# A change to a kernel

A Trainium2 kernel in raw Bass. Each change is traced through the code before it is run; then its result is given, and at the end why.

## The inputs

The reference program's inputs, by name, type and shape:

~~~text
x: float32 [1, 2048, 256]
ctx_1024: float32 [1, 1601, 256]
g_xattn: float32 [1]
g_ffn: float32 [1]
L0_xattn_Wq: float32 [256, 32]
L0_xattn_bq: float32 [32]
L0_xattn_Wk: float32 [256, 32]
L0_xattn_bk: float32 [32]
L0_xattn_Wv: float32 [256, 32]
L0_xattn_bv: float32 [32]
L0_xattn_Wo: float32 [32, 256]
L0_xattn_bo: float32 [256]
L0_ffn_router_w: float32 [256, 8]
L0_ffn_router_b: float32 [8]
L0_ffn_w1: float32 [8, 256, 1024]
L0_ffn_b1: float32 [8, 1024]
L0_ffn_w2: float32 [8, 1024, 256]
L0_ffn_b2: float32 [8, 256]
~~~

## The kernel

This version passes the check below. Parts that the changes do not touch are left out, as marked.

~~~python
from contextlib import ExitStack
import numpy as np
import concourse.bass as bass
from concourse import mybir
F32 = mybir.dt.float32
F32R = mybir.dt.float32r
BF16 = mybir.dt.bfloat16
U16 = mybir.dt.uint16
I32 = mybir.dt.int32
U32 = mybir.dt.uint32
ALU = mybir.AluOpType
ACT = mybir.ActivationFunctionType
AX = mybir.AxisListType
P = 128
S = 2048
D = 256
KEYS = 1601
NH = 8
HD = 4
# ... lines 20 to 25 left out
NC = 4
CT = QT // NC
CW = CT * P
NKT = -(-KEYS // P)
FULLKT = KEYS // P
KREST = KEYS - FULLKT * P
HG = 4
NG = NH // HG
KB = [(0, 512), (512, 512), (1024, 512), (1536, KREST)]
NKB = len(KB) * NG
MAXW = 401
MAXSTEP = 400
QUARTERS = 4
UQ = 2
UW = UQ * P
PARTS = CT // UQ
PER_CHUNK = NG * PARTS
# ... lines 43 to 46 left out
ROW_V = 28
KROW_M = 24
# ... lines 49 to 54 left out
KD = D // P
NF = FF // P
UP_BANKS = (3, 4, 7)
NT = TOPK // P
# ... lines 59 to 66 left out
C_ID, C_LOW, C_GRP = 0, 128, 256
C_MASK = 384
C_HEAD = 389
C_PT = 391
C_ONE = C_PT + 2 * QT
C_ALL = C_ONE + 128
C_IOTA = C_ALL
C_END = C_IOTA + P
# ... lines 75 to 96 left out
def build(nc, x, ctxt, g_x, g_f, Wq, bq, Wk, bk, Wv, bv, Wo, bo, rw, rb, w1, b1, w2, b2, cf, cdigits, out, x2d):
# ... lines 98 to 105 left out
    with es:
        def sb(name, shape, dt=F32):
            return es.enter_context(nc.sbuf_tensor(name, shape, dt))
        def sem(name):
            return es.enter_context(nc.semaphore(name))
        cst = sb("cst", [P, C_END])
        digits = sb("digits", [P, STEPS, WAYS - 1, E])
        ident = cst[:, C_ID:C_ID + P]
        ident_bf = sb("ident_bf", [P, P], BF16)
# ... lines 115 to 130 left out
        def ar(name, shape, dt=F32):
            return arena.enter_context(nc.sbuf_tensor(name, shape, dt))
        kpad = ar("kpad", [P, NG, 2, KEYS], BF16)
        vp = ar("vp", [P, NKT, NG, HG, 32])
        qrows = ar("qrows", [P, NG, S], BF16)
        xs = ar("xs", [P, QT, D])
# ... lines 137 to 162 stand in the diff
        rw_pad = ar("rw_pad", [P, KD, 32])
# ... lines 164 to 176 left out
        with nc.sbuf_tensor("ctx_sb", [P, NKT, D], F32) as ctx_sb, nc.sbuf_tensor("ctxT", [P, KD, KEYS], F32) as ctxT:
# ... lines 178 to 204 left out
        rest = sb("rest", [P, 2, QT, E])
# ... lines 206 to 221 left out
        idx_get = sb("idx_get", [P, NT], U32)
# ... lines 223 to 246 stand in the diff
        s_sc, s_ex, s_pv, s_o = sem("scores"), sem("probs_ready"), sem("pv_done"), sem("o_taken")
        s_S, s_rec, s_on = sem("o_transposed"), sem("rowsum_inverse"), sem("o_normalised")
        s_N, s_Nt = sem("o_back"), sem("o_back_taken")
        s_wt = sem("wo_scaled")
        s_W, s_x1, s_X, s_Xt, s_R, s_lg = [sem(n) for n in ("wo_done", "x1_ready", "x2_transposed", "x2T_taken", "router_done", "logits")]
        s_out1, s_x2st = sem("x1_stored"), sem("x2_stored")
        s_b1p, s_b1t = sem("b1_transposed"), sem("b1_ready")
        s_dve = sem("vector_chain")
# ... lines 255 to 272 left out
        def at_least(eng, s, n):
            if isinstance(n, int) and n <= 0:
                return
            eng.wait_ge(s, n)
        def apart(eng, s, n):
            at_least(eng, s, n)
            if not isinstance(n, int):
                eng.nop(nofuse=True)
        def unit(u):
            c, r = divmod(u, PER_CHUNK)
            return c, r // PARTS, r % PARTS, r
# ... lines 284 to 293 left out
        def band(p):
# ... lines 295 to 301 stand in the diff
        def part_of(c, half):
# ... lines 303 to 310 left out
        def xn_at(c):
            return XN_FIRST if c == 0 else XN_LATER
        def values_at(u, kt):
# ... lines 314 to 342 stand in the diff
                sp.dma_start(ctx_sb[:, 4 * j:4 * j + 4, :], ctx_v[:, 4 * j:4 * j + 4, :]).then_inc(s_ctx[j], 16)
                if j == 0:
                    sp.dma_start(xs[:, 0:CT, :], x_v[:, 0:CT, :]).then_inc(s_x[0], 16)
            sp.dma_start(ctx_sb[0:KREST, FULLKT, :], ctxt[0, FULLKT * P:KEYS, :]).then_inc(s_ctx[3], 16)
# ... lines 347 to 378 left out
            for e in range(1, E):
# ... lines 380 to 384 left out
                for half in range(2):
                    n = PAIRS * (e - 1) + 2 * half + 2
                    sp.wait_ge(s_w2h, n)
                    sp.wait_ge(s_w2l, n)
                    load_w2(e, half)
            sp.wait_ge(s_out1, 16 * (NC + 1))
            sp.wait_ge(s_x2st, 16 * (NC + 2))
            sp.wait_ge(s_put, 16 * NT * E)
# ... lines 393 to 404 stand in the diff
                nc.gpsimd.tensor_scalar(rs, mv, EPS, None, ALU.add).then_inc(s_ve, 1)
# ... lines 406 to 417 left out
            def add_bo(c):
                apart(pool, s_xn, c + 1)
                nc.gpsimd.tensor_tensor(xs[:, bass.ts(c, CT), :], xs[:, bass.ts(c, CT), :],
                                        bob[:, :].unsqueeze(1).to_broadcast([P, CT, D]), ALU.add).then_inc(s_xb, 1)
            def add_wo(c):
                pool.wait_ge(s_xb, c + 1)
# ... lines 424 to 437 stand in the diff
            pool.wait_ge(s_rp, 1)
            nc.gpsimd.tensor_copy(rw_pad[:, :, 0:E], rw_sb[:, :, :]).then_inc(s_rp, 1)
            pool.wait_ge(s_bob, 1)
# ... lines 441 to 449 left out
            def ln2_apply(c):
# ... lines 451 to 453 left out
                for t in range(CT):
# ... lines 455 to 468 stand in the diff
                    if pair == PAIRS // 2:
                        pool.wait_ge(s_mp, UNITS)
# ... lines 471 to 475 left out
                    nc.gpsimd.tensor_tensor(w1l[:, :, a:a + 2 * P], w1raw[:, :, a:a + 2 * P],
                                            w1h[:, :, a:a + 2 * P].bitcast(F32), ALU.subtract).then_inc(s_w1l, 1)
                    pool.wait_ge(s_w2h, pair + 1)
# ... lines 479 to 485 stand in the diff
                    ln1_apply(c + 1)
                    add_bo(c + 1)
# ... lines 488 to 495 stand in the diff
                if 0 < c < LAST:
# ... lines 497 to 548 left out
        @block.scalar
# ... lines 550 to 613 stand in the diff
            def next_bank():
# ... lines 615 to 629 stand in the diff
                act.wait_ge(s_sc, 2 * step + p + 1)
                if p == 0:
                    at_least(act, s_pv, step + 1 - PROBS)
                out_p = probs[0:w, step % PROBS, 2 * p:2 * p + 2, :].rearrange("p h q -> p (h q)")
                nc.scalar.activation(out_p, ps[0:w, next_bank(), :], ACT.Exp, scale=float(SCALE)).then_inc(s_ex, 1)
# ... lines 635 to 644 left out
            def scale_wo(c, odd, bank):
# ... lines 646 to 648 left out
                nc.scalar.activation(x2[:, odd:CT:2, :], ps[:, bank, :].rearrange("p (t d) -> p t d", d=D), ACT.Copy,
                                     scale=tg[:, 0:1]).then_inc(s_wt, 1)
# ... lines 651 to 671 left out
            for u in range(UNITS):
                c, g, h, r = unit(u)
                for kt in range(NKT):
# ... lines 675 to 680 left out
                    if c > 0 and (r, kt) == BACK_AT:
                        take_N(c - 1, 0, next_bank())
                    if c > 0 and (r, kt) == WO_AT:
                        for odd in range(2):
# ... lines 685 to 694 stand in the diff
                        take_R(c - 1, next_bank())
                    if c > 0 and (r, kt) == ROUTER_AT[1]:
                        take_L(c - 1, next_bank())
# ... lines 698 to 724 left out
            for e in range(E):
                for f in range(NF):
# ... lines 727 to 730 left out
                    bias = b1T[:, n:n + 1]
# ... lines 732 to 743 left out
        def _(dve):
            chain = [0]
            def link(ins):
                chain[0] += 1
# ... lines 748 to 779 stand in the diff
                last = nc.vector.bn_stats(stats1[:, CT * c + t, :], xs[:, CT * c + t, :])
# ... lines 781 to 805 left out
            def ln2_apply_half(half):
                dve.wait_ge(s_x2st, 16 * (LAST + 1))
                dve.wait_ge(s_rs2, LAST + half + 1)
# ... lines 809 to 844 stand in the diff
                return dve_bank(taken[0] - 1)
            def max_tile(n):
# ... lines 847 to 849 left out
                b = next_bank()
                nc.vector.tensor_reduce(mquart[:, u % 2, t, a, :, kq], ps[:, b:b + 2, 0:MAXW], AX.X, ALU.max).then_inc(s_mr, 1)
                if j == TILES - 1:
# ... lines 853 to 866 stand in the diff
                sums = ps[:, bank, :].rearrange("p (t h r) -> p t h r", t=CT, h=HG)
                dve.wait_ge(s_S, n + 1)
                nc.vector.reciprocal(rec[:, a:b, :], sums[:, a:b, :, HD]).then_inc(s_rec, 1)
# ... lines 870 to 898 left out
            def take_L_half(half, bank):
                dve.wait_ge(s_R, LAST + half + 1)
                t = CT * LAST + UQ * half
                nc.vector.tensor_tensor(lg[:, t:t + UQ, :], ps[:, bank, 0:UQ * E].rearrange("p (t e) -> p t e", e=E),
                                        rbb[:, :].unsqueeze(1).to_broadcast([P, UQ, E]), ALU.add).then_inc(s_lg, 1)
# ... lines 904 to 910 stand in the diff
                    dve.wait_ge(s_tg, 1)
                    nc.vector.tensor_scalar(bob[:, :], bob[:, :], tg[:, 0:1], None, ALU.mult).then_inc(s_bob, 1)
# ... lines 913 to 963 left out
            def centre_and_scale(bank):
                dve.wait_ge(s_R, LAST + 2)
                for i in range(UQ):
                    nc.vector.scalar_tensor_tensor(centred[:, i, :], colsum[:, :], negmu[:, i:i + 1], ps[:, bank, E * i:E * i + E],
                                                   ALU.mult, ALU.add).then_inc(s_ctr, 1)
                dve.wait_ge(s_rs2, NC + 1)
                for i in range(UQ):
                    dve.wait_ge(s_ctr, i + 1)
# ... lines 972 to 978 stand in the diff
            dve.wait_ge(s_cs, 1)
            nc.vector.tensor_copy(colsum[:, :], ps[:, 2, UQ * E:UQ * E + E])
# ... lines 981 to 1060 left out
            def onehots(e, q):
# ... lines 1062 to 1064 left out
                if e < FIRST_SLOTS:
                    out, row = onehot[:, :, a:a + NT], iota_x[:, :, a:a + NT]
                    pos = pos_row[:, n:n + NT].unsqueeze(1).to_broadcast([P, P, NT])
                else:
                    out, row = by_tile[:, a:a + NT, :], iota_b[:, :].unsqueeze(1).to_broadcast([P, NT, P])
# ... lines 1070 to 1128 left out
        def _(pe):
            mm = nc.tensor.matmul
            def keep_busy(n):
                for _ in range(n):
# ... lines 1133 to 1171 stand in the diff
                    n = KD * j + k
                    at_least(pe, (s_ctt, s_ctt1)[k], j - 1)
                    for t in range(4 if j < 3 else 1):
                        w = kt_rows(4 * j + t)
                        last = nc.tensor.transpose(ps[:, CTX_BANKS[n % 4], P * t:P * t + w], ctx_sb[0:w, 4 * j + t, P * k:P * k + P],
                                                   cst[0:w, C_ID:C_ID + w])
# ... lines 1178 to 1201 stand in the diff
                if n >= 3:
                    pe.wait_ge(*act_readers[n - 3])
                act_readers.append(reader)
                return act_bank(n)
# ... lines 1206 to 1211 left out
            def max_tile(n):
                u, j = divmod(n, TILES)
# ... lines 1214 to 1223 stand in the diff
                lo, q = MAXSTEP * kq, CW * c + UW * h + P * t
# ... lines 1225 to 1227 left out
            def place_max(u):
                c, g, h, r = unit(u)
# ... lines 1230 to 1239 stand in the diff
                w = kt_rows(kt)
                bank = next_act((s_ex, 2 * (NKT * u + kt) + p + 1))
# ... lines 1242 to 1294 left out
            def turn_router(c, bank):
                pe.wait_ge(s_lt, c + 1)
                nc.tensor.transpose(ps[:, bank, 0:P], lgT[:, :], ident).then_inc(s_R2, 1)
            def router_half(half, bank):
                pe.wait_ge(s_Xt, KD * LAST + half + 1)
                for i, t in enumerate(part_tiles(LAST, half)):
# ... lines 1301 to 1330 stand in the diff
            place_max(0)
            keep_busy(2)
# ... lines 1333 to 1340 stand in the diff
                    scores(u, kt, 0)
# ... lines 1342 to 1354 left out
                    if c > 0 and (r, kt) == WO_AT:
                        pe.wait_ge(s_Nt, c)
                        even = next_act((s_wt, 2 * (c - 1) + 1))
                        wo(c - 1, range(CT), (even, next_act((s_wt, 2 * c))))
# ... lines 1359 to 1367 stand in the diff
                    if c > 0 and (r, kt) == ROUTER_AT[0]:
                        router(c - 1, next_act((s_lt, c)))
# ... lines 1370 to 1511 left out
~~~

## The check

Each version is built for the chip and then run in the instruction-level simulator with its race detector on. The run must end, and the outputs must be finite and agree with the reference within bounds. A version can fail by a data race, a semaphore race, a deadlock, NaN or inf, wrong values, a read of memory that it has not written, or a refusal by the build. The simulator fills memory that was never written with NaN and refuses most reads of bytes that still belong to an earlier tile. The race detector takes semaphore waits and drains, with what follows from them, as order. Queue order serves between TensorE's matmuls and transposes, except in the row-tile case below; on another engine it does not order a compute instruction's write after an earlier compute instruction's read, whatever the distance. It also counts as data races, when nothing orders them, two engines on one PSUM bank and 32-partition quadrant, reads included; two matmuls from different row tiles of one tiling mode into one bank and quadrant; and two Pool instructions in which different Q7 cores both read or both write the same 16 partitions, the cores being counted from each operand's start partition. A wait on an engine's compute instruction covers its earlier compute instructions. Most reads of SBUF or PSUM bytes last written under another tensor's name are refused, padding included.

## Change 1, to the kernel above

~~~diff
--- before.py
+++ after.py
@@ -137,26 +137,19 @@
         qfull = ar("qfull", [P, NG, CW], BF16)
         xn = ar("xn", [P, CT, D])
         xnT = ar("xnT", [P, KD, CW])
-        xf = ar("xf", [P, 3, CW])
-        c1 = ar("c1", [P, CW], BF16)
-        t1 = ar("t1", [P, CW])
-        c2 = ar("c2", [P, CW], BF16)
-        krows = ar("krows", [P, 2, CW], BF16)
+        ktok = ar("ktok", [P, NKT, NG, P], BF16)
+        kres = ar("kres", [P, CW // HD])
+        qtok = ar("qtok", [P, 2, CT, NG, P], BF16)
+        qsb = ar("qsb", [P, CW // HD])
+        qres = ar("qres", [P, CW // HD])
         osb = ar("osb", [P, NG, CW])
         rec = ar("rec", [P, CT, HG])
         on = ar("on", [P, CT, NG, HG, HD])
-        mparts = ar("mparts", [P, UQ, HG, 32], BF16)
         mquart = ar("mquart", [P, 2, UQ, 2, 2, QUARTERS])
         nmax = ar("nmax", [P, UQ, HG])
         wq_sb = ar("wq_sb", [P, KD, 32])
-        wk_sb = ar("wk_sb", [P, KD, 32])
-        wv_sb = ar("wv_sb", [P, KD, 32])
+        wkv_sb = ar("wkv_sb", [P, KD, 64])
         bias_sb = ar("bias_sb", [1, 3 * 32])
-        wqr = ar("wqr", [P, KD, NG, P])
-        wkr = ar("wkr", [P, KD, NG, P])
-        bqkr = ar("bqkr", [1, 2 * NG, P])
-        biasqk = ar("biasqk", [P, 2 * NG])
-        biasneg = ar("biasneg", [P, 2 * NG])
         wo_sb = ar("wo_sb", [2 * NH * HD, D])
         bob = ar("bob", [P, D])
         rw_sb = ar("rw_sb", [P, KD, E])
@@ -223,24 +216,28 @@
         idx_mid = sb("idx_mid", [P, NT], U32)
         idx_put = sb("idx_put", [P, NT], U32)
         ps = es.enter_context(nc.psum_tensor("ps", [P, 8, 512], F32))
-        PV, JOB, SPARE = 7, 2, 7
+        PV, SPARE = 7, 7
         by_tile = onehot[:, :, :].rearrange("p r t -> p (r t)").rearrange("p (t r) -> p t r", r=P)
         CTX_BANKS, XN_BANKS = (0, 1, 3, 6), (0, 1)
-        job = ps[:, JOB, :]
+        KV_BANKS, TURN_BANKS, Q_BANK, QT_BANK = (4, 5, 4, 5), (2, 6, 2, 1), 3, 0
+        kparts = ktok[:, :, :, :].rearrange("p n g (h j d) -> p (n g h) j d", j=8, d=HD)
+        qparts = [qtok[:, i, :, :, :].rearrange("p t g (h j d) -> p (t g h) j d", j=8, d=HD) for i in range(2)]
+        HEADS = CT * NH
         s_cst, s_wts, s_gate, s_rwts, s_b1, s_b2 = [sem(n) for n in ("consts_in", "weights_in", "gates_in", "router_in", "b1_in", "b2_in")]
         s_x = [sem(f"x_in{c}") for c in range(NC)]
         s_ctx = [sem(f"ctx_in{c}") for c in range(4)]
-        s_zero, s_wrep, s_tg, s_bob, s_bf = [sem(n) for n in ("zeroed", "weights_spread", "tanh_done", "bo_scaled", "consts_cast")]
-        s_biasp, s_bias = sem("bias_psum"), sem("bias_ready")
+        s_zero, s_tg, s_bob, s_bf = [sem(n) for n in ("zeroed", "tanh_done", "bo_scaled", "consts_cast")]
         s_ct, s_ctt, s_ctt1 = sem("ctx_transposed"), sem("ctx_taken_low_half"), sem("ctx_taken_high_half")
-        s_kp = sem("k_projected")
-        s_v, s_vp = sem("v_transposed"), sem("v_ready")
+        s_kv, s_vp = sem("kv_projected"), sem("v_ready")
+        s_khi, s_kh5, s_ktok, s_kt = [sem(n) for n in ("k_high", "k_high_again", "k_tokens", "k_turned")]
         s_st1, s_mv1, s_ve1, s_rs1, s_xn = [sem(n) for n in ("ln1_stats", "ln1_mean_var", "ln1_var_eps", "ln1_rstd", "ln1_out")]
         s_st2, s_mv2, s_ve2, s_rs2, s_x2 = [sem(n) for n in ("ln2_stats", "ln2_mean_var", "ln2_var_eps", "ln2_rstd", "ln2_out")]
         s_xb = sem("x_plus_bo")
         s_T, s_Tt, s_Q = sem("xn_transposed"), sem("xn_taken"), sem("q_projected")
-        s_xf, s_c1, s_t1, s_c2, s_rows, s_kpad0, s_kpad1 = [sem(n) for n in (
-            "qk_biased", "qk_high", "qk_rest", "qk_middle", "qk_rows", "k_padded_group0", "k_padded_group1")]
+        s_kd, s_ka, s_kpad1 = [sem(n) for n in ("k_even_heads_group0", "k_odd_heads_group0", "k_padded_group1")]
+        s_qhi, s_qh4, s_q0 = [sem(n) for n in ("q_high", "q_high_again_chunk0", "q_tokens_chunk0")]
+        s_qtk, s_qmid, s_qrest, s_qd = [sem(n) for n in ("q_taken", "q_middle", "q_rest", "q_tokens")]
+        s_qt, s_qr = sem("q_turned"), sem("q_rows")
         s_nm, s_lgr = sem("max_negated"), sem("logits_taken")
         s_rp, s_lt, s_R2 = sem("router_weights_padded"), sem("router_taken"), sem("router_turned")
         s_mm, s_mr, s_mp, s_mpl, s_qf = [sem(n) for n in ("max_scores", "max_reduced", "max_parts", "max_placed", "q_full")]
@@ -295,7 +292,7 @@
             return slice(64 * p, 64 * p + 64)
         PLACE = 11
         O_THIS, O_LAST, BACK_AT, WO_AT = (2, 5), (0, 5), (0, 7), (0, 9)
-        XN_FIRST, XN_LATER, Q_AT = ((0, 7), (0, 9)), ((0, 0), (0, 3)), ((1, 3), (1, 7))
+        XN_FIRST, XN_LATER, Q_AT, ROWS_AT = ((0, 7), (0, 9)), ((0, 0), (0, 3)), (1, 3), ((1, 7), (1, 9))
         X2_AT, ROUTER_AT = ((2, 7), (2, 9)), ((2, 10), (3, 0))
         LAST = NC - 1
         HALF_O, HALF_BACK, HALF_WO, HALF_B1, HALF_X2, HALF_ROUTER = [(UNITS - 1, k) for k in (2, 3, 5, 8, 10, 12)]
@@ -314,29 +311,21 @@
             return [(u, kt - 2) if kt > 1 else (u - 1, NKT - 2 + kt)] if u > 0 or kt > 1 else []
         def take_at(u):
             return 1
-        FIRST_VALUES, FIRST_KEYS, FIRST_QUERIES = (2, 6, 10, 13), (3, 7), 11
-        FIRST_WORK = (0, 2, 3, 4, 6, 7, 10, 11, 12, 13)
-        BLOCKS = [("k", j, 0) for j in range(4)] + [("q", 0, 0)] + [("k", j, 1) for j in range(4)] + [("q", 0, 1)]
-        def rows_of(c, g):
-            return BLOCKS.index(("q", 0, g)) + 1 if c == 0 else NKB + NG * c + g + 1
+        FIRST_KEYS, FIRST_QUERIES = (1, 3, 5, 7), 9
+        def block_rows(j):
+            return (4, P) if j < 3 else (1, KREST)
+        def keys_of(j):
+            return slice(NH * 4 * j, NH * (4 * j + block_rows(j)[0]))
         def down_out(e, t):
             if e == LAST_E and t >= FIRST_OUT:
                 return (6, 1)[t - FIRST_OUT], 0
             return 5 + t // 2, D * (t % 2)
-        def split_rest(eng, op, n, half, w):
-            apart(eng, s_rows, n)
-            apart(eng, s_c1, n + 1)
-            apart(eng, s_xf, n + 1)
-            op.tensor_tensor(t1[:, 0:w], xf[:, half, 0:w], c1[:, 0:w], ALU.add).then_inc(s_t1, 1)
-        def split_rows(eng, op, n, w, dst):
-            apart(eng, s_c2, n + 1)
-            op.tensor_tensor(dst, t1[:, 0:w], c2[:, 0:w], ALU.add).then_inc(s_rows, 1)
         @block.sync
         def _(sp):
             sp.sem_inc(s_x2st, 16)
             sp.dma_start(cst[:, :], cf).then_inc(s_cst, 16)
-            for t, w in ((wk_sb, Wk), (wq_sb, Wq), (wv_sb, Wv)):
-                sp.dma_start(t[:, :, :], w.rearrange("(k p) n -> p k n", p=P)).then_inc(s_wts, 16)
+            for t, w in ((wkv_sb[:, :, 0:32], Wk), (wkv_sb[:, :, 32:64], Wv), (wq_sb[:, :, :], Wq)):
+                sp.dma_start(t, w.rearrange("(k p) n -> p k n", p=P)).then_inc(s_wts, 16)
             for j, b in enumerate((bq, bk, bv)):
                 sp.dma_start(bias_sb[0:1, 32 * j:32 * j + 32], b.rearrange("(o n) -> o n", o=1)).then_inc(s_wts, 16)
             for j in range(3):
@@ -393,12 +382,12 @@
         @block.gpsimd
         def _(pool):
             nc.gpsimd.memset(mhalfp[:, :], -0.5)
-            nc.gpsimd.memset(wqr[:, :, :, :], 0.0)
-            nc.gpsimd.memset(wkr[:, :, :, :], 0.0)
-            nc.gpsimd.memset(bqkr[:, :, :], 0.0).then_inc(s_zero, 1)
-            nc.gpsimd.memset(mparts[:, :, :, :], 0.0).then_inc(s_zero, 1)
+            nc.gpsimd.memset(ktok[:, :, :, :], 0.0).then_inc(s_zero, 1)
+            pool.wait_ge(s_zero, 1)
+            nc.gpsimd.memset(kparts[:, :, KROW_M // HD, 0:2], 1.0).then_inc(s_zero, 1)
+            nc.gpsimd.memset(qtok[:, :, :, :, :], 0.0).then_inc(s_zero, 1)
             nc.gpsimd.memset(vp[:, :, :, :, :], 0.0).then_inc(s_zero, 1)
-            pool.wait_ge(s_zero, 3)
+            pool.wait_ge(s_zero, 4)
             nc.gpsimd.memset(vp[:, :, :, :, HD:HD + 1].rearrange("p k g h d -> p (k g h) d"), 1.0).then_inc(s_zero, 1)
             def rstd(c, mv, rs, s_mv, s_ve, s_rs):
                 pool.wait_ge(s_mv, c + 1)
@@ -424,14 +413,14 @@
                 pool.wait_ge(s_wt, 2 * (c + 1))
                 rows = xs[:, CT * c:CT * c + CT, :]
                 nc.gpsimd.tensor_tensor(rows, rows, x2[:, :, :], ALU.add).then_inc(s_x1, 1)
+            def high_again(j):
+                ms, w = keys_of(j), block_rows(j)[1]
+                pool.wait_ge(s_khi, j + 1)
+                nc.gpsimd.tensor_copy(kparts[0:w, ms, 5, :], kparts[0:w, ms, 0, :]).then_inc(s_kh5, 1)
+            high_again(0)
             rstd_1(0)
-            for b, (lo, w) in enumerate(KB):
-                split_rest(pool, nc.gpsimd, 5 + b, (5 + b) % 2, w)
-                pool.wait_ge(s_kpad0, 4)
-                at_least(pool, s_kpad1, b - 1)
-                split_rows(pool, nc.gpsimd, 5 + b, w, krows[:, b % 2, 0:w])
-            split_rest(pool, nc.gpsimd, 9, 1, CW)
-            split_rows(pool, nc.gpsimd, 9, CW, qrows[:, 1, 0:CW])
+            for j in range(1, 4):
+                high_again(j)
             rstd_1(1)
             nc.gpsimd.memset(rw_pad[:, :, :], 0.0).then_inc(s_rp, 1)
             pool.wait_ge(s_rwts, 80)
@@ -455,14 +444,21 @@
                     last = nc.gpsimd.tensor_scalar(x2[:, t, :], xs[:, CT * c + t, :], mv2[:, t, 0:1], rstd2[:, t:t + 1],
                                                    ALU.subtract, ALU.mult)
                 last.then_inc(s_x2, 1)
-            def split_queries(c, g, n):
-                pool.wait_ge(s_t1, n)
-                pool.wait_ge(s_xf, n + 1)
-                nc.gpsimd.tensor_scalar(c1[:, :], xf[:, g, :], cst[:, C_MASK:C_MASK + 1], None, ALU.mult).then_inc(s_c1, 1)
-                split_rest(pool, nc.gpsimd, n, g, CW)
-                pool.wait_ge(s_t1, n + 1)
-                nc.gpsimd.tensor_scalar(c2[:, :], t1[:, :], cst[:, C_MASK + 1:C_MASK + 2], None, ALU.mult).then_inc(s_c2, 1)
-                split_rows(pool, nc.gpsimd, n, CW, qrows[:, g, CW * c:CW * c + CW])
+            def split_queries(c):
+                parts, q = qparts[c % 2], qsb[:, :].rearrange("p (m d) -> p m d", d=HD)
+                rest = qres[:, :].rearrange("p (m d) -> p m d", d=HD)
+                pool.wait_ge(s_qtk, c)
+                if c > 1:
+                    pool.wait_ge(s_mpl, PER_CHUNK * (c - 1))
+                    nc.gpsimd.memset(parts[:, :, KROW_M // HD, 0:2], 0.0)
+                nc.gpsimd.tensor_copy(parts[:, :, 0:2, :], q.unsqueeze(2).to_broadcast([P, HEADS, 2, HD])).then_inc(s_qhi, 1)
+                pool.wait_ge(s_qhi, c)
+                nc.gpsimd.tensor_tensor(rest, q, parts[:, :, 0, :], ALU.subtract).then_inc(s_qrest, 1)
+                nc.gpsimd.tensor_copy(parts[:, :, 4, :], q)
+                pool.wait_ge(s_qrest, c)
+                nc.gpsimd.tensor_copy(parts[:, :, 2:4, :], rest.unsqueeze(2).to_broadcast([P, HEADS, 2, HD])).then_inc(s_qmid, 1)
+                pool.wait_ge(s_qmid, c)
+                nc.gpsimd.tensor_tensor(parts[:, :, 5, :], rest, parts[:, :, 2, :], ALU.subtract).then_inc(s_qd, 1)
             def first_weights():
                 for pair in range(PAIRS):
                     a, f = 2 * P * pair, 2 * pair
@@ -479,7 +475,6 @@
                     nc.gpsimd.tensor_tensor(w2l[:, f:f + 2, :], w2raw[:, f:f + 2, :],
                                             w2h[:, f:f + 2, :].bitcast(F32), ALU.subtract).then_inc(s_w2l, 1)
             for c in range(NC):
-                n = NKB + NG * (c + 1)
                 if c + 1 < NC:
                     if c > 0:
                         rstd_1(c + 1)
@@ -488,8 +483,7 @@
                 if c > 0:
                     add_wo(c - 1)
                 if c + 1 < NC:
-                    for g in range(NG):
-                        split_queries(c + 1, g, n + g)
+                    split_queries(c + 1)
                 if c > 0:
                     rstd_2(c - 1)
                     ln2_apply(c - 1)
@@ -550,64 +544,54 @@
         def _(act):
             def take(dst, src, s):
                 return nc.scalar.activation(dst, src, ACT.Copy).then_inc(s, 1)
-            def qk_bias(n, half, kind, g, w, bank, s_ready, cnt_ready):
-                col = NG * (kind == "k") + g
-                bias = biasqk[:, col:col + 1]
-                act.wait_ge(s_ready, cnt_ready)
-                at_least(act, s_t1, n if n < len(BLOCKS) else n - 1)
-                if half < 2 and n < len(BLOCKS):
-                    at_least(act, s_v, len([b for b in BLOCKS[:max(n - 1, 0)] if b[0] == "k"]))
-                mask = C_MASK + 2 * (kind == "k")
-                if n < len(BLOCKS):
-                    nc.scalar.activation(c1[:, 0:w], ps[:, bank, 0:w], ACT.Identity, bias=biasneg[:, col:col + 1],
-                                         scale=cst[:, mask:mask + 1]).then_inc(s_c1, 1)
-                nc.scalar.activation(xf[:, half, 0:w], ps[:, bank, 0:w], ACT.Identity, bias=bias).then_inc(s_xf, 1)
-            def take_v(j, g, bank=PV):
-                tiles, w = (4, P) if j < 3 else (1, KREST)
-                if (j, g) == (0, 0):
-                    act.wait_ge(s_zero, 4)
-                act.wait_ge(s_v, 4 * g + j + 1)
-                for t in range(tiles):
-                    last = nc.scalar.activation(vp[0:w, 4 * j + t, g, :, 0:HD],
-                                                ps[0:w, bank, P * t:P * t + P].rearrange("p (h r) -> p h r", h=HG)[:, :, ROW_V:], ACT.Copy)
-                last.then_inc(s_vp, 1)
-            def split_middle(n, kind, w):
-                at_least(act, s_rows, n)
-                act.wait_ge(s_t1, n + 1)
-                mask = C_MASK + 2 * (kind == "k") + 1
-                nc.scalar.activation(c2[:, 0:w], t1[:, 0:w], ACT.Copy, scale=cst[:, mask:mask + 1]).then_inc(s_c2, 1)
             act.wait_ge(s_cst, 16)
             nc.scalar.activation(ident_bf[:, :], ident, ACT.Copy).then_inc(s_bf, 1)
             def take_ctx(j):
                 act.wait_ge(s_ct, KD * j + 1)
                 w = KB[j][1]
                 take(ctxT[:, 0, 512 * j:512 * j + w], ps[:, CTX_BANKS[KD * j % 4], 0:w], s_ctt)
-            def bias_k(j):
-                qk_bias(j, j % 2, "k", 0, KB[j][1], 4 + j % 2, s_kp, j + 1)
+            def keys_high(j):
+                (tiles, w), ms = block_rows(j), keys_of(j)
+                act.wait_ge(s_kv, j + 1)
+                act.wait_ge(s_zero, 2)
+                k, v = [ps[0:w, KV_BANKS[j], P * i:P * i + 32 * tiles].rearrange("p (m d) -> p m d", d=HD) for i in range(2)]
+                nc.scalar.activation(kparts[0:w, ms, 0:4:2, :], k.unsqueeze(2).to_broadcast([w, NH * tiles, 2, HD]), ACT.Copy).then_inc(s_khi, 1)
+                act.wait_ge(s_zero, 5)
+                nc.scalar.activation(vp[:, :, :, :, :].rearrange("p k g h d -> p (k g h) d")[0:w, ms, 0:HD], v, ACT.Copy).then_inc(s_vp, 1)
+            def pad_odd(j):
+                lo, w = KB[j]
+                act.wait_ge(s_kt, j + 1)
+                nc.scalar.activation(kpad[:, 0, 1, lo:lo + w], ps[:, TURN_BANKS[j], 0:w], ACT.Copy,
+                                     scale=cst[:, C_HEAD + 1:C_HEAD + 2]).then_inc(s_ka, 1)
+            def take_q(c, g, bank):
+                act.wait_ge(s_qt, NG * c + g + 1)
+                take(qrows[:, g, CW * c:CW * c + CW], ps[:, bank, :], s_qr)
             take_ctx(0)
             take_ctx(1)
-            act.wait_ge(s_bias, 1)
-            bias_k(0)
+            keys_high(0)
             take_ctx(2)
-            bias_k(1)
-            take_v(0, 0)
+            keys_high(1)
             take_ctx(3)
-            bias_k(2)
             for k in range(KD):
                 act.wait_ge(s_T, k + 1)
                 take(xnT[:, k, :], ps[:, XN_BANKS[k], :], s_Tt)
-            take_v(1, 0)
-            bias_k(3)
-            qk_bias(4, 2, "q", 0, CW, JOB, s_Q, 1)
-            take_v(2, 0)
-            take_v(3, 0)
+            keys_high(2)
+            pad_odd(0)
+            keys_high(3)
+            act.wait_ge(s_Q, 1)
+            act.wait_ge(s_zero, 3)
+            nc.scalar.activation(qparts[0][:, :, 4, :], ps[:, Q_BANK, 0:CW // HD].rearrange("p (m d) -> p m d", d=HD), ACT.Copy).then_inc(s_qh4, 1)
+            pad_odd(1)
+            take_q(0, 0, QT_BANK)
+            pad_odd(2)
+            pad_odd(3)
             act.wait_ge(s_gate, 48)
             nc.scalar.activation(tg[:, :], gates[:, :], ACT.Tanh).then_inc(s_tg, 1)
-            def pad_k1(j):
+            def pad_k1(j, bank):
                 lo, w = KB[j]
-                act.wait_ge(s_rows, 5 + j + 1)
+                act.wait_ge(s_kt, 4 + j + 1)
                 for b in range(2):
-                    last = nc.scalar.activation(kpad[:, 1, b, lo:lo + w], krows[:, j % 2, 0:w], ACT.Copy,
+                    last = nc.scalar.activation(kpad[:, 1, b, lo:lo + w], ps[:, bank, 0:w], ACT.Copy,
                                                 scale=cst[:, C_HEAD + b:C_HEAD + b + 1])
                 last.then_inc(s_kpad1, 1)
             taken = [0]
@@ -615,15 +599,12 @@
                 taken[0] += 1
                 return act_bank(taken[0] - 1)
             for j in range(4):
-                qk_bias(5 + j, (5 + j) % 2, "k", 1, KB[j][1], next_bank(), s_kp, 4 + j + 1)
-                if j > 0:
-                    take_v(j - 1, 1, next_bank())
-                    pad_k1(j - 1)
-                split_middle(5 + j, "k", KB[j][1])
-            qk_bias(9, 1, "q", 1, CW, next_bank(), s_Q, 2)
-            take_v(3, 1, next_bank())
-            pad_k1(3)
-            split_middle(9, "q", CW)
+                pad_k1(j, next_bank())
+            take_q(0, 1, next_bank())
+            def take_q_tokens(c, bank):
+                act.wait_ge(s_Q, c + 1)
+                at_least(act, s_qd, c - 1)
+                take(qsb[:, :], ps[:, bank, 0:CW // HD], s_qtk)
             def exp(u, kt, p):
                 w = kt_rows(kt)
                 step = NKT * u + kt
@@ -685,10 +666,10 @@
                             scale_wo(c - 1, odd, next_bank())
                     if c + 1 < NC and (r, kt) in xn_at(c):
                         take_xn(c + 1, xn_at(c).index((r, kt)), next_bank())
-                    if c + 1 < NC and (r, kt) in Q_AT:
-                        k = Q_AT.index((r, kt))
-                        n = NKB + NG * (c + 1) + k
-                        qk_bias(n, k, "q", k, CW, next_bank(), s_Q, NG * (c + 1) + k + 1)
+                    if c + 1 < NC and (r, kt) == Q_AT:
+                        take_q_tokens(c + 1, next_bank())
+                    if c + 1 < NC and (r, kt) in ROWS_AT:
+                        take_q(c + 1, ROWS_AT.index((r, kt)), next_bank())
                     if c > 0 and (r, kt) in X2_AT:
                         take_X(c - 1, X2_AT.index((r, kt)), next_bank())
                     if c > 0 and (r, kt) == ROUTER_AT[0]:
@@ -748,32 +729,6 @@
                 ins.then_inc(s_dve, 1)
                 dve.wait_ge(s_dve, chain[0])
             dve.wait_ge(s_cst, 16)
-            dve.wait_ge(s_zero, 1)
-            dve.wait_ge(s_wts, 96)
-            for w, r in ((wk_sb, wkr), (wq_sb, wqr)):
-                for k in range(KD):
-                    for g in range(NG):
-                        last = nc.vector.tensor_copy(
-                            r[:, k, g, :].rearrange("p (h j d) -> p h j d", h=HG, d=HD)[:, :, 0:6, :],
-                            w[:, k, 16 * g:16 * g + 16].rearrange("p (h d) -> p h d", d=HD).unsqueeze(2).to_broadcast([P, HG, 6, HD]))
-            for g in range(NG):
-                for k in range(KD):
-                    nc.vector.tensor_copy(wkr[:, k, g, :].rearrange("p (h r) -> p h r", h=HG)[:, :, ROW_V:],
-                                          wv_sb[:, k, 16 * g:16 * g + 16].rearrange("p (h d) -> p h d", d=HD))
-                nc.vector.tensor_copy(bqkr[:, NG + g, :].rearrange("p (h r) -> p h r", h=HG)[:, :, ROW_V:],
-                                      bias_sb[:, 64 + 16 * g:64 + 16 * g + 16].rearrange("p (h d) -> p h d", d=HD))
-            for j in range(2):
-                for g in range(NG):
-                    last = nc.vector.tensor_copy(
-                        bqkr[:, NG * j + g, :].rearrange("p (h j d) -> p h j d", h=HG, d=HD)[:, :, 0:6, :],
-                        bias_sb[:, 32 * j + 16 * g:32 * j + 16 * g + 16].rearrange("p (h d) -> p h d", d=HD).unsqueeze(2).to_broadcast([1, HG, 6, HD]))
-            last.then_inc(s_wrep, 1)
-            dve.wait_ge(s_biasp, 1)
-            nc.vector.tensor_copy(biasqk[:, 0:NG], job[:, 0:NG])
-            nc.vector.tensor_scalar(biasneg[:, 0:NG], job[:, 0:NG], cst[:, C_MASK:C_MASK + 1], None, ALU.mult)
-            nc.vector.tensor_scalar(biasneg[:, NG:2 * NG], job[:, NG:2 * NG], cst[:, C_MASK + 2:C_MASK + 3], None, ALU.mult)
-            nc.vector.tensor_scalar(biasqk[:, NG:2 * NG], job[:, NG:2 * NG], cst[:, C_MASK + 4:C_MASK + 5], None,
-                                    ALU.add).then_inc(s_bias, 1)
             def ln1_stats(c, t):
                 if t == 0:
                     dve.wait_ge(s_x[c], 16)
@@ -809,36 +764,47 @@
                 for t in part_tiles(LAST, half):
                     last = nc.vector.tensor_scalar(x2[:, t, :], xs[:, CT * LAST + t, :], mv2[:, t, 0:1], rstd2[:, t:t + 1], ALU.subtract, ALU.mult)
                 last.then_inc(s_x2, 1)
-            def split(n, half, w, mask, dst):
-                split_rest(dve, nc.vector, n, half, w)
-                dve.wait_ge(s_t1, n + 1)
-                nc.vector.tensor_scalar(c2[:, 0:w], t1[:, 0:w], cst[:, C_MASK + mask + 1:C_MASK + mask + 2], None, ALU.mult).then_inc(s_c2, 1)
-                split_rows(dve, nc.vector, n, w, dst)
             def take_ctx(j):
                 w = KB[j][1]
                 dve.wait_ge(s_ct, KD * j + 2)
                 nc.vector.tensor_copy(ctxT[:, 1, 512 * j:512 * j + w], ps[:, CTX_BANKS[(KD * j + 1) % 4], 0:w]).then_inc(s_ctt1, 1)
             def keys_split(j):
+                (tiles, w), ms = block_rows(j), keys_of(j)
+                k, rest = [a.rearrange("p (m d) -> p m d", d=HD) for a in (ps[0:w, KV_BANKS[j], 0:32 * tiles], kres[0:w, 0:32 * tiles])]
+                dve.wait_ge(s_khi, j + 1)
+                at_least(dve, s_ktok, j)
+                link(nc.vector.tensor_tensor(rest, k, kparts[0:w, ms, 0, :], ALU.subtract))
+                link(nc.vector.tensor_copy(kparts[0:w, ms, 1:5:2, :], rest.unsqueeze(2).to_broadcast([w, NH * tiles, 2, HD])))
+                nc.vector.tensor_tensor(kparts[0:w, ms, 4, :], rest, kparts[0:w, ms, 1, :], ALU.subtract).then_inc(s_ktok, 1)
+            def pad_even(j):
                 lo, w = KB[j]
-                split(j, j % 2, w, 2, krows[:, j % 2, 0:w])
-                dve.wait_ge(s_rows, j + 1)
-                for b in range(2):
-                    last = nc.vector.tensor_scalar(kpad[:, 0, b, lo:lo + w], krows[:, j % 2, 0:w],
-                                                   cst[:, C_HEAD + b:C_HEAD + b + 1], None, ALU.mult)
-                last.then_inc(s_kpad0, 1)
+                dve.wait_ge(s_kt, j + 1)
+                nc.vector.tensor_scalar(kpad[:, 0, 0, lo:lo + w], ps[:, TURN_BANKS[j], 0:w], cst[:, C_HEAD:C_HEAD + 1], None, ALU.mult).then_inc(s_kd, 1)
+            def first_queries():
+                q, rest = [a.rearrange("p (m d) -> p m d", d=HD) for a in (ps[:, Q_BANK, 0:CW // HD], qres[:, :])]
+                parts = qparts[0]
+                dve.wait_ge(s_Q, 1)
+                dve.wait_ge(s_zero, 3)
+                link(nc.vector.tensor_copy(parts[:, :, 0:2, :], q.unsqueeze(2).to_broadcast([P, HEADS, 2, HD])))
+                link(nc.vector.tensor_tensor(rest, q, parts[:, :, 0, :], ALU.subtract))
+                link(nc.vector.tensor_copy(parts[:, :, 2:4, :], rest.unsqueeze(2).to_broadcast([P, HEADS, 2, HD])))
+                nc.vector.tensor_tensor(parts[:, :, 5, :], rest, parts[:, :, 2, :], ALU.subtract).then_inc(s_q0, 1)
             take_ctx(0)
             for t in range(CT):
                 ln1_stats(0, t)
             take_ctx(1)
             ln1_aggr(0)
+            keys_split(0)
             take_ctx(2)
-            keys_split(0)
             ln1_apply_first()
+            keys_split(1)
             take_ctx(3)
-            keys_split(1)
+            pad_even(0)
             keys_split(2)
             keys_split(3)
-            split(4, 2, CW, 0, qrows[:, 0, 0:CW])
+            first_queries()
+            for j in range(1, 4):
+                pad_even(j)
             taken = [0]
             def next_bank():
                 taken[0] += 1
@@ -853,14 +819,13 @@
                     max_parts(u)
             def max_parts(u):
                 dve.wait_ge(s_mr, TILES * (u + 1))
-                at_least(dve, s_mpl, u)
-                def spread(t, row):
-                    return t[:, :, :, row].rearrange("p t (b a) -> p t a b", a=2)
-                nc.vector.tensor_reduce(spread(mparts, KROW_M), mquart[:, u % 2, :, :, :, :], AX.X, ALU.max, negate=True)
+                c, g, h, r = unit(u)
+                placed = qtok[:, c % 2, UQ * h:UQ * h + UQ, g, :].rearrange("p t (h r) -> p t h r", r=32)
+                nc.vector.tensor_reduce(placed[:, :, :, KROW_M].rearrange("p t (b a) -> p t a b", a=2), mquart[:, u % 2, :, :, :, :], AX.X, ALU.max, negate=True)
                 nc.vector.tensor_reduce(nmax[:, :, :].rearrange("p t (b a) -> p t a b", a=2), mquart[:, u % 2, :, :, :, :], AX.X, ALU.max,
                                         negate=True).then_inc(s_nm, 1)
                 dve.wait_ge(s_nm, u + 1)
-                nc.vector.tensor_tensor(mparts[:, :, :, KROW_M + 1], nmax[:, :, :], mparts[:, :, :, KROW_M], ALU.subtract).then_inc(s_mp, 1)
+                nc.vector.tensor_tensor(placed[:, :, :, KROW_M + 1], nmax[:, :, :], placed[:, :, :, KROW_M], ALU.subtract).then_inc(s_mp, 1)
             def normalise(c, g, half, bank):
                 n, ts = o_part(c, g, half), part_tiles(c, half) if g == 1 else range(CT)
                 a, b = ts[0], ts[-1] + 1
@@ -904,7 +869,6 @@
             def take_b1(bank):
                 dve.wait_ge(s_b1p, 1)
                 nc.vector.tensor_copy(b1T[:, :], ps[:, bank, 0:E * NF]).then_inc(s_b1t, 1)
-            dve.wait_ge(s_zero, 2)
             for n in range(TILES):
                 max_tile(n)
                 if n == 10:
@@ -972,7 +936,7 @@
                     nc.vector.scalar_tensor_tensor(lg[:, EARLY_T + i, :], centred[:, i, :], rstd2[:, UQ + i:UQ + i + 1], rbb[:, :],
                                                    ALU.mult, ALU.add).then_inc(s_lg, 1)
             dve.wait_ge(s_lg, NC)
-            dve.wait_ge(s_rows, NKB + NG * NC)
+            dve.wait_ge(s_qr, NG * NC)
             shift_by_max(0, 0, EARLY_T)
             nc.vector.memset(met[:, 0, 0, :], 0.0)
             nc.vector.memset(onesw[:, :], 1.0)
@@ -1133,39 +1097,55 @@
                     mm(ps[:, SPARE, :].rearrange("p (r c) -> p r c", c=P), ident_bf[:, :], ident_bf[:, :].unsqueeze(1).to_broadcast([P, 4, P]), start=True, stop=True)
             pe.wait_ge(s_bf, 1)
             keep_busy(12)
-            pe.wait_ge(s_wrep, 1)
-            for j in range(2 * NG):
-                last = mm(job[:, j:j + 1], bqkr[:, j, :], cst[0:1, C_ONE:C_ONE + 1], start=True, stop=True)
-            last.then_inc(s_biasp, 1)
-            keep_busy(4)
-            def k_project(j, g, bank, ks=range(KD)):
-                lo, w = KB[j]
-                pe.wait_ge(s_ctt, 4 if g else j + 1)
-                pe.wait_ge(s_ctt1, 4 if g else j + 1)
-                for k in ks:
-                    last = mm(ps[:, bank, 0:w], wkr[:, k, g, :], ctxT[:, k, lo:lo + w], start=(k == 0), stop=(k == KD - 1))
-                if k == KD - 1:
-                    last.then_inc(s_kp, 1)
-            def transpose_v(j, g, bank=PV):
-                n = BLOCKS.index(("k", j, g))
-                tiles, w = (4, P) if j < 3 else (1, KREST)
-                pe.wait_ge(s_xf, n + 1)
-                if g == 0:
-                    at_least(pe, s_vp, j)
-                for t in range(tiles):
-                    last = nc.tensor.transpose(ps[0:w, bank, P * t:P * t + P], xf[:, n % 2, P * t:P * t + w], ident)
-                last.then_inc(s_v, 1)
+            def project_kv(j):
+                (tiles, w), bank = block_rows(j), KV_BANKS[j]
+                if j == 0:
+                    pe.wait_ge(s_wts, 96)
+                pe.wait_ge(s_ctt, j + 1)
+                pe.wait_ge(s_ctt1, j + 1)
+                if j > 1:
+                    pe.wait_ge(s_vp, j - 1)
+                    pe.wait_ge(s_ktok, j - 1)
+                kv = ps[0:w, bank, 0:2 * P].rearrange("p (x n c) -> p x n c", x=2, c=32)
+                mm(kv[:, :, 0:tiles, :], cst[0:1, C_ONE:C_ONE + w],
+                   bias_sb[0:1, 32:96].rearrange("o (x c) -> o x c", x=2).unsqueeze(2).to_broadcast([1, 2, tiles, 32]),
+                   start=True, stop=False, skip_group_check=True)
+                for i in range(tiles):
+                    a = P * (4 * j + i)
+                    for k in range(KD):
+                        last = mm(kv[:, :, i, :], ctxT[:, k, a:a + w], wkv_sb[:, k, :].rearrange("p (x c) -> p x c", x=2),
+                                  start=False, stop=(k == KD - 1), skip_group_check=True)
+                last.then_inc(s_kv, 1)
+            def turn_keys(j, g, bank):
+                tiles, w = block_rows(j)
+                pe.wait_ge(s_ktok, j + 1)
+                pe.wait_ge(s_kh5, j + 1)
+                for i in range(tiles):
+                    last = mm(ps[:, bank, P * i:P * i + w], ktok[0:w, 4 * j + i, g, :], ident_bf[0:w, 0:w], start=True, stop=True)
+                last.then_inc(s_kt, 1)
             def transpose_xn(c, k, bank):
                 pe.wait_ge(s_xn, c + 1)
                 for t in range(CT):
                     last = nc.tensor.transpose(ps[:, bank, P * t:P * t + P], xn[:, t, P * k:P * k + P], ident)
                 last.then_inc(s_T, 1)
-            def q_project(c, g, bank, ks=range(KD)):
+            def project_q(c, bank):
                 pe.wait_ge(s_Tt, KD * (c + 1))
-                for k in ks:
-                    last = mm(ps[:, bank, :], wqr[:, k, g, :], xnT[:, k, :], start=(k == 0), stop=(k == KD - 1))
-                if k == KD - 1:
-                    last.then_inc(s_Q, 1)
+                q = ps[:, bank, 0:CW // HD].rearrange("p (t n) -> p t n", n=32)
+                mm(q, cst[0:1, C_ONE:C_ONE + P], bias_sb[0:1, 0:32].unsqueeze(1).to_broadcast([1, CT, 32]),
+                   start=True, stop=False, skip_group_check=True)
+                for t in range(CT):
+                    for k in range(KD):
+                        last = mm(q[:, t, :], xnT[:, k, P * t:P * t + P], wq_sb[:, k, :], start=False, stop=(k == KD - 1), skip_group_check=True)
+                last.then_inc(s_Q, 1)
+            def turn_q(c, g, bank):
+                if c == 0:
+                    pe.wait_ge(s_q0, 1)
+                    pe.wait_ge(s_qh4, 1)
+                else:
+                    pe.wait_ge(s_qd, c)
+                for t in range(CT):
+                    last = mm(ps[:, bank, P * t:P * t + P], qtok[:, c % 2, t, g, :], ident_bf[:, :], start=True, stop=True)
+                last.then_inc(s_qt, 1)
             def transpose_ctx(j):
                 pe.wait_ge(s_ctx[j], 16)
                 for k in range(KD):
@@ -1178,24 +1158,27 @@
                     last.then_inc(s_ct, 1)
             transpose_ctx(0)
             transpose_ctx(1)
-            pe.wait_ge(s_bias, 1)
-            k_project(0, 0, 4)
+            project_kv(0)
             transpose_ctx(2)
-            k_project(1, 0, 5)
-            transpose_v(0, 0)
+            project_kv(1)
             transpose_ctx(3)
-            pe.wait_ge(s_xf, 1)
-            k_project(2, 0, 4)
+            turn_keys(0, 0, TURN_BANKS[0])
             pe.wait_ge(s_ctt, 3)
             pe.wait_ge(s_ctt1, 3)
             for k in range(KD):
                 transpose_xn(0, k, XN_BANKS[k])
-            transpose_v(1, 0)
-            pe.wait_ge(s_xf, 2)
-            k_project(3, 0, 5)
-            q_project(0, 0, JOB)
-            transpose_v(2, 0)
-            transpose_v(3, 0)
+            project_kv(2)
+            pe.wait_ge(s_ctt1, 4)
+            turn_keys(1, 0, TURN_BANKS[1])
+            project_kv(3)
+            pe.wait_ge(s_ctt, 4)
+            project_q(0, Q_BANK)
+            pe.wait_ge(s_kd, 1)
+            pe.wait_ge(s_ka, 1)
+            turn_keys(2, 0, TURN_BANKS[2])
+            turn_keys(3, 0, TURN_BANKS[3])
+            keep_busy(2)
+            turn_q(0, 0, QT_BANK)
             act_readers, dve_readers = [], []
             def next_act(reader):
                 n = len(act_readers)
@@ -1214,10 +1197,12 @@
                 c, g, h, r = unit(u)
                 t, a, kq = j // (2 * QUARTERS), j // QUARTERS % 2, j % QUARTERS
                 if j == 0 and h == 0:
-                    pe.wait_ge(s_rows, rows_of(c, g))
+                    pe.wait_ge(s_qr, NG * c + g + 1)
                 if n < 4:
-                    pe.wait_ge(s_kpad0, n + 1)
-                    pe.wait_ge(s_xf, 4)
+                    pe.wait_ge(s_kd, n + 1)
+                    pe.wait_ge(s_ka, n + 1)
+                    pe.wait_ge(s_vp, len(KB))
+                    pe.wait_ge(s_ktok, len(KB))
                 if (c, g, h, j) == (0, 1, 0, 0):
                     pe.wait_ge(s_kpad1, 4)
                 bank = next_dve((s_mr, n + 1))
@@ -1230,10 +1215,8 @@
                 q = CW * c + UW * h
                 pe.wait_ge(s_mp, u + 1)
                 bank = next_act((s_qf, u + 1))
-                mm(ps[:, bank, 0:UW], ident_bf[:, :], qrows[:, g, q:q + UW], start=True, stop=False, skip_group_check=True)
                 for t in range(UQ):
-                    last = mm(ps[:, bank, P * t:P * t + P], mparts[:, t, :, :].rearrange("p h r -> p (h r)"), ident_bf[:, :],
-                              start=False, stop=True, skip_group_check=True)
+                    last = mm(ps[:, bank, P * t:P * t + P], qtok[:, c % 2, UQ * h + t, g, :], ident_bf[:, :], start=True, stop=True)
                 last.then_inc(s_mpl, 1)
             def scores(u, kt, p):
                 c, g, h, r = unit(u)
@@ -1301,30 +1284,14 @@
                     for k in range(KD):
                         last = mm(ps[:, bank, E * i:E * i + E], x2T[:, k, P * t:P * t + P], rw_sb[:, k, :], start=(k == 0), stop=(k == KD - 1))
                 last.then_inc(s_R, 1)
-            k_project(0, 1, next_act((s_xf, 6)))
-            pe.wait_ge(s_vp, len(KB))
             for n in range(TILES):
                 max_tile(n)
-                if n == 0:
-                    k_project(1, 1, next_act((s_xf, 7)))
-                if n in FIRST_VALUES:
-                    j = FIRST_VALUES.index(n)
-                    if j == 0:
-                        pe.wait_ge(s_xf, 5)
-                    transpose_v(j, 1, next_act((s_vp, 5 + j)))
-                if n == FIRST_KEYS[0]:
-                    third = next_act((s_xf, 8))
-                    k_project(2, 1, third, (0,))
-                if n == FIRST_KEYS[0] + 1:
-                    k_project(2, 1, third, (1,))
-                if n == FIRST_KEYS[1]:
-                    k_project(3, 1, next_act((s_xf, 9)))
-                if n == FIRST_QUERIES:
-                    queries = next_act((s_xf, 10))
-                    q_project(0, 1, queries, (0,))
-                if n == FIRST_QUERIES + 1:
-                    q_project(0, 1, queries, (1,))
-                if n not in FIRST_WORK:
+                if n in FIRST_KEYS:
+                    j = FIRST_KEYS.index(n)
+                    turn_keys(j, 1, next_act((s_kpad1, j + 1)))
+                elif n == FIRST_QUERIES:
+                    turn_q(0, 1, next_act((s_qr, 2)))
+                else:
                     keep_busy(2)
             keep_busy(6)
             pe.wait_ge(s_rwts, 80)
@@ -1333,8 +1300,6 @@
             for u in range(UNITS):
                 c, g, h, r = unit(u)
                 pe.wait_ge(s_qf, u + 1)
-                if (c, r) == (0, PARTS):
-                    pe.wait_ge(s_vp, len(KB) * NG)
                 for kt in range(NKT):
                     for n in range(tiles_by(u, 2 * kt - 1), tiles_by(u, 2 * kt)):
                         max_tile(n)
@@ -1359,9 +1324,11 @@
                     if c + 1 < NC and (r, kt) in xn_at(c):
                         k = xn_at(c).index((r, kt))
                         transpose_xn(c + 1, k, next_act((s_Tt, KD * (c + 1) + k + 1)))
-                    if c + 1 < NC and (r, kt) in Q_AT:
-                        k = Q_AT.index((r, kt))
-                        q_project(c + 1, k, next_act((s_xf, NKB + NG * (c + 1) + k + 1)))
+                    if c + 1 < NC and (r, kt) == Q_AT:
+                        project_q(c + 1, next_act((s_qtk, c + 1)))
+                    if c + 1 < NC and (r, kt) in ROWS_AT:
+                        k = ROWS_AT.index((r, kt))
+                        turn_q(c + 1, k, next_act((s_qr, NG * (c + 1) + k + 1)))
                     if c > 0 and (r, kt) in X2_AT:
                         k = X2_AT.index((r, kt))
                         transpose_x2(c - 1, k, next_act((s_Xt, KD * (c - 1) + k + 1)))
~~~

### Trace

1. The diff, in order.
- Buffers: xf, c1, t1, c2, krows, mparts, wk_sb, wv_sb, wqr, wkr, bqkr and the bias tiles go.
- Banks: KV_BANKS (4,5,4,5), TURN_BANKS (2,6,2,1), Q_BANK 3, QT_BANK 0. kparts and qparts are views of ktok and qtok.
- Semaphores: s_kv, s_khi, s_kh5, s_ktok, s_kt, s_kd, s_ka and the s_q* set replace s_xf, s_c1, s_t1, s_c2, s_rows and others.
- Sync: Wk and Wv go into halves of wkv_sb.
- Pool: memsets of ktok and qtok, `high_again`, a new `split_queries`.
- ScalarE: `keys_high`, `pad_odd`, `take_q`, `pad_k1` from PSUM, `take_q_tokens`.
- VectorE: `keys_split`, `pad_even`, `first_queries`; `max_parts` writes into qtok.
- TensorE: `project_kv`, `turn_keys`, `project_q`, `turn_q`, a new start order, a shorter `place_max`.

2. Space. Removed per partition: xf 6144, t1 2048, c1 1024, c2 1024, krows 2048, wqr 2048, wkr 2048, bqkr 2048 bytes and more. Added: ktok 13*2*128*2 = 6656, qtok 4096, kres, qsb, qres and wkv_sb 512 each. The total shrinks, so space is no concern.

3. Layout. Does `kv[:, x, n, c]` match the key views? Column is 128x + 32n + c and c = 4*head + d, so m = 8*tile + head. kparts flattens (n g h) as 8n + 4g + h, the same number. For j = 3, `keys_of` gives 96:104, one tile of 65 rows. Parts: keys high at 0, 2, 5, middle at 1, 3, low at 4. Queries have high at 0, 1, 4, middle at 2, 3, low at 5. The products are hh, mh, hm, mm, lh, hl, which is a sound set. Row 24 is part 6, where `kparts[:, :, KROW_M // HD, 0:2]` becomes 1.0. The values agree.

4. Accumulation. The bias matmul in `project_kv` has start=True and covers both x halves of every tile; the rest have start=False. The Trainium skill (PSUM) says first_mm clears bits for the bank and the quadrants written, after which flagless matmuls add where a bit is set. One clear per bank is made, and every column used is set by the bias matmul. No partial sum is lost.

5. Is anything read unwritten? bias_sb and wkv_sb are covered by `pe.wait_ge(s_wts, 96)`, six DMAs of 16. ktok is zeroed, then `s_zero >= 2` guards ScalarE's writes. qtok is zeroed under count 3, which both first-chunk writers wait for. Rows 24 and 25 of qtok are zero at first for c = 0 and 1; for c > 1 Pool clears them after `s_mpl >= PER_CHUNK*(c-1)`. Closed by those waits.

6. PE bank reuse in the start phase. `project_kv(2)` overwrites bank 4 after `s_vp >= 1` and `s_ktok >= 1`, which cover ScalarE's and VectorE's reads of it. `project_q(0)` enters bank 3 after `s_ctt >= 4`. `turn_keys(2)` enters bank 2 after `s_kd >= 1` and `s_ka >= 1`. `turn_q(0, 0)` enters bank 0 after the xn takes (`s_Tt >= 2`, met in project_q). PE writes against readers are ordered here. The printed lines do not give `act_bank` and `dve_bank`, so later ring banks are not judged.

7. Start order, for a cycle. ScalarE take_ctx(0), (1), keys_high(0); PE project_kv(0) needs only those takes and VectorE's take_ctx(0). VectorE keys_split(0) needs s_khi 1; Pool high_again(0) likewise, before rstd_1(0). PE turn_keys(0) follows both. ln1_apply_first follows keys_split(0) and needs Pool's rstd, whose inputs come from ln1_aggr, issued earlier. No cycle shows.

8. Readers against readers in the KV banks. ScalarE in `keys_high(j)` issues two reads of bank KV_BANKS[j]: k, columns 0:128 (0:32 for j = 3), with `.then_inc(s_khi, 1)`, then after `act.wait_ge(s_zero, 5)` v, columns 128:256 (128:160 for j = 3), with `.then_inc(s_vp, 1)`. VectorE in `keys_split(j)` waits `s_khi >= j + 1` and `s_ktok >= j`, then runs `tensor_tensor(rest, k, ...)`, with k at `ps[0:w, KV_BANKS[j], 0:32 * tiles]`. Does a wait order that read with ScalarE's v read? At j = 0: bank 4, partitions 0 to 127, all four quadrants. s_khi reaches 1 when the k copy ends; the v copy is issued right after, and VectorE's subtract is released by the same event. VectorE waits on s_vp nowhere in `keys_split`, and ScalarE's v copy does not wait on s_ktok. Both touch one 2 KiB bank, since 256 fp32 columns fill half of it. The Trainium skill (PSUM) says any two engines at one bank and quadrant collide, reads against reads at disjoint columns included.

9. Could an indirect order close it? VectorE's earlier waits at j = 0 are `s_cst`, take_ctx(0), (1) and the LN statistics, whose sources (PE, DMA or VectorE itself) precede project_kv(0) or are unrelated to s_vp. ScalarE's `s_zero >= 5` comes from Pool memsets only, issued before `high_again`. For j = 1 (bank 5) the extra waits are take_ctx(2) and rstd, neither after vp 2. For j = 3 (65 partitions, quadrants 0 to 2) s_khi 4 again precedes the v read. The pair stays unordered in the trips traced.

10. Other places of the same kind. Bank 3: ScalarE waits `s_Q >= 1` and copies Q_BANK with s_qh4; VectorE's `first_queries` waits `s_Q >= 1` and reads Q_BANK. Neither waits for the other. TURN_BANKS[j]: `pad_odd` on ScalarE and `pad_even` on VectorE both wait `s_kt >= j + 1` and read the same bank on all partitions, with only PE waiting for both s_ka and s_kd. For j = 0 in bank 2, take_ctx(3), before pad_even, gives nothing about s_ka. These are two more unordered pairs.

11. Weighing. Layout, accumulation, first writes and the start order hold in what is printed. The two-engine reads of banks 4 and 5, 2 and 6, and 3 are unordered by program structure, whatever the timing, and the check counts reads of one bank and quadrant. The first met is ScalarE's v copy against VectorE's subtract in bank 4. The forecast is a data race by PSUM bank conflict.

Verdict before the run: it fails with a data race (chance of passing: 6 in 100).

### Result

The version failed with a data race.

~~~text
PsumBankConflict: PSUM bank conflict (core 0): DVE READ(ps) and the earlier Activation READ(ps) both use PSUM bank 4, partitions 0-31, and nothing orders them: the earlier instruction is Activation instruction #5 and engine DVE is only synchronized with Activation instructions through #4.
Prior Instruction I-737 : ACT Activation wait:S[zeroed]>=5 out=[dt.float32@vp_set:[[3328, 128], [32, 32], [1, 4]]] in=[dt.float32@ps_set+2176:[[4096, 128], [1, 128]], 0, 1, 0] func=ActivationFunctionType.Copy  update:S[v_ready]++1
Current Instruction I-2471 : DVE TensorTensor wait:S[k_high]>=1 out=[dt.float32@kres_set:[[128, 128], [1, 128]]] in=[dt.float32@ps_set+2048:[[4096, 128], [1, 128]], dt.bfloat16@ktok_set:[[3328, 128], [32, 32], [1, 4]]] op=AluOpType.subtract  update:S[vector_chain]++1
~~~

## Trying a fix

Step 8 found this fault: DVE's subtract in `keys_split(0)` waits only for `k_high` 1, Activation instruction #4, while #5, the `v_ready` copy, reads bank 4. A repair can supply waits between both readers; step 10's pairs on `Q_BANK` and `TURN_BANKS` can be ordered in the same way.

~~~diff
--- before.py
+++ after.py
@@ -562,4 +562,5 @@
                 lo, w = KB[j]
                 act.wait_ge(s_kt, j + 1)
+                act.wait_ge(s_kd, j + 1)
                 nc.scalar.activation(kpad[:, 0, 1, lo:lo + w], ps[:, TURN_BANKS[j], 0:w], ACT.Copy,
                                      scale=cst[:, C_HEAD + 1:C_HEAD + 2]).then_inc(s_ka, 1)
@@ -773,4 +774,5 @@
                 k, rest = [a.rearrange("p (m d) -> p m d", d=HD) for a in (ps[0:w, KV_BANKS[j], 0:32 * tiles], kres[0:w, 0:32 * tiles])]
                 dve.wait_ge(s_khi, j + 1)
+                dve.wait_ge(s_vp, j + 1)
                 at_least(dve, s_ktok, j)
                 link(nc.vector.tensor_tensor(rest, k, kparts[0:w, ms, 0, :], ALU.subtract))
@@ -785,4 +787,5 @@
                 parts = qparts[0]
                 dve.wait_ge(s_Q, 1)
+                dve.wait_ge(s_qh4, 1)
                 dve.wait_ge(s_zero, 3)
                 link(nc.vector.tensor_copy(parts[:, :, 0:2, :], q.unsqueeze(2).to_broadcast([P, HEADS, 2, HD])))
~~~

Each pair of readers gets one wait: VectorE after the value copy and after `s_qh4`, ScalarE after `s_kd`. The counts match the trips, and every awaited instruction depends only on work placed earlier, so no cycle appears. No space is added. The main risk is a hidden fault where the rings of `act_bank` and `dve_bank`, both left out, reuse banks 1, 2 or 6 before the later pads have read them. Chance of passing: 74 in 100.

The patched version passed the check.

The pass confirms that the three waits leave the check nothing to report and cause no deadlock; the patched version was not run on a chip. They cure the fault at its place and give up the overlap of ScalarE's and VectorE's reads of the key and value, query and turned-key banks. No run tested the `s_qh4` or `s_kd` wait alone. The forecast's risk about the rings is a guess at left-out lines.

## Why change 1 failed

The rule that decides, from the check and the PSUM page of the Trainium skill, goes by bank and quadrant, reads included. A wait on an engine's compute instruction covers that one and its earlier compute instructions, never the next. Before the change VectorE worked on ScalarE's SBUF copy `xf`, so the two did not meet in PSUM here.

On trn2 the page reports PSUM_COLLISION and mostly wrong read data when such reads overlap in time, so results on a chip can be wrong; this was not run there.

The trace in hindsight. Step 8 decided it, and step 9 rightly found no indirect order.
Step 7 is false in "needs only those takes and VectorE's take_ctx(0)": `project_kv(0)` also has `pe.wait_ge(s_wts, 96)`, as step 5 says. The absence of a cycle is unaffected.
Step 11's list "banks 4 and 5, 2 and 6, and 3" leaves out bank 1, which `TURN_BANKS` (2, 6, 2, 1) gives for j = 3.
Step 6 set the ring banks aside because `act_bank` and `dve_bank` are left out.
Step 10's further pairs follow from the printed waits, but no message names them. The patched version orders both: VectorE waits for `s_qh4` in `first_queries`, and ScalarE waits for `s_kd` in `pad_odd`.

To carry over. When a change puts two engines on one PSUM bank and 32-partition quadrant, reads included and even at disjoint columns, check that waits or drains order each access of one engine against each access of the other. A semaphore raised by an engine's instruction does not cover that engine's later accesses.
